# A change to a kernel

A Trainium2 kernel in raw Bass for eight cores. Each change is traced through the code before it is run; then its result is given, and at the end why.

## The reference

~~~python
import numpy as np
import jax
import jax.numpy as jnp
def _softmax(x, axis=-1):
    return jax.nn.softmax(x, axis=axis)
def _gelu(x):
    return jax.nn.gelu(x, approximate=True)
def _silu(x):
    return jax.nn.silu(x)
def _sigmoid(x):
    return jax.nn.sigmoid(x)
def _layernorm(x, axis=-1, eps=1e-05):
    m = jnp.mean(x, axis=axis, keepdims=True)
    v = jnp.var(x, axis=axis, keepdims=True)
    return (x - m) / jnp.sqrt(v + eps)
def _scatter_add(tgt, idx, src, axis=0):
    return tgt.at[idx].add(src)
def _segment_sum(src, seg, n):
    return jax.ops.segment_sum(src, seg, n)
kernel_name = 'mk_adj_resnorm_d1_adj_r2_efff45'
def setup_inputs(seed: int=0):
    np.random.seed(seed)
    _w = jnp.asarray
    def _rec_inputs():
        import jax
        import jax.numpy as jnp
        _gk = jax.random.key(seed)
        x = -0.000929 + 1 * jax.random.normal(jax.random.fold_in(_gk, 1), (8192, 64), jnp.float32)
        _w = (1.0 + jnp.arange(8192, dtype=jnp.float32)) ** (-0.5)
        _w = _w / _w.mean()
        _pij = jnp.clip(0.000488281 * _w[:, None] * _w[None, :], 0.0, 1.0)
        _a = jax.random.uniform(jax.random.fold_in(_gk, 2), (8192, 8192)) < _pij
        _af = _a.astype(jnp.float32)
        adj = _af
        return (x, adj)
    x, adj = _rec_inputs()
    def _L0_gnn_setup():
        import jax, jax.numpy as jnp
        import numpy as np
        N, D_IN, D_OUT = (8192, 64, 64)
        AVG_DEG = 32.0
        L2_EPS = 1e-12
        key = jax.random.key(seed)
        kx, ka, kw, kb = jax.random.split(key, 4)
        X = jax.random.normal(kx, (N, D_IN), dtype=jnp.float32)
        adj = (jax.random.uniform(ka, (N, N)) < AVG_DEG / N).astype(jnp.float32)
        bound = 1.0 / np.sqrt(2 * D_IN)
        W = jax.random.uniform(kw, (2 * D_IN, D_OUT), dtype=jnp.float32, minval=-bound, maxval=bound)
        b = jax.random.uniform(kb, (D_OUT,), dtype=jnp.float32, minval=-bound, maxval=bound)
        return {'X': X, 'adj': adj, 'W': W, 'b': b}
    _L0_gnn_all = _L0_gnn_setup()
    _L0_gnn_in = {k: v for k, v in _L0_gnn_all.items() if k in ('W', 'b')}
    del _L0_gnn_all
    return {'x': x, 'adj': adj, 'L0_gnn_W': _L0_gnn_in['W'], 'L0_gnn_b': _L0_gnn_in['b']}
def reference(x, adj, L0_gnn_W, L0_gnn_b):
    import jax
    import jax.numpy as jnp
    def _L0_gnn_ref(X, adj, W, b):
        import jax, jax.numpy as jnp
        import numpy as np
        N, D_IN, D_OUT = (8192, 64, 64)
        AVG_DEG = 32.0
        L2_EPS = 1e-12
        deg = jnp.clip(jnp.sum(adj, axis=1, keepdims=True) + 1.0, 1.0, None)
        h_neigh = (adj @ X + X) / deg
        concat = jnp.concatenate([X, h_neigh], axis=1)
        z = concat @ W + b
        out = jax.nn.relu(z)
        norm = jnp.linalg.norm(out, axis=1, keepdims=True)
        return out / jnp.maximum(norm, L2_EPS)
    x = _layernorm(x + _L0_gnn_ref(x, adj, L0_gnn_W, L0_gnn_b), axis=-1)
    return x
_drawn_inputs = setup_inputs
def setup_inputs(seed=0):
    import zlib
    import numpy as np
    out = dict(_drawn_inputs(seed))
    spreads = {}
    factors = {'L0_gnn_b': 3.586}
    for name, (base, spread) in spreads.items():
        noise = np.random.default_rng([zlib.crc32(name.encode()), seed]).standard_normal(out[name].shape)
        drawn = base * np.exp(spread * noise) if base else spread * noise
        out[name] = jnp.asarray(drawn.astype(out[name].dtype))
    for name, factor in factors.items():
        out[name] = (out[name] * factor).astype(out[name].dtype)
    return out
~~~

## The kernel

This version passes the check below.

~~~python
from contextlib import ExitStack
import numpy as np
import concourse.bass as bass
from concourse import mybir
CORES = 8
N = 8192
D = 64
P = 128
NB = N // P
OWN = NB // CORES
BANK = 512
L2_EPS = 1e-12
LN_EPS = 1e-5
GROUPS = (4, 3, 1)
STEPS = ((2,) * 32, (2,) * 32, (2, 2) + (4,) * 14 + (2, 2))
LAST = len(GROUPS) - 1
BASE = [sum(GROUPS[:g]) for g in range(len(GROUPS))]
X_PARTS = 8
PART = NB // X_PARTS
SLOTS = 28
SUM_CHUNKS = 2
SUM_STEPS = SUM_CHUNKS * STEPS[0][0]
FOLDS = SUM_STEPS.bit_length() - 1
HALVES = (slice(0, P // 2), slice(P // 2, P))
ADD_OWN_AT = 5
TRANSPOSE_OWN_AT, SELF_PART_AT = 5, 6
TURN_AT = (8, 11, 15, 18, 22, 25, 29, 32)
PRODUCT_AT = (10, 13, 17, 20, 24, 27, 31, 34)
START_LAST_AT = 45
NEIGHBOURS_AT = (None, 3, 1)
DEGREES_AT = (None, 3, 5)
ENDING_AT = 4
assert sum(GROUPS) == OWN and all(sum(s) == NB for s in STEPS) and max(GROUPS) * P <= BANK
assert GROUPS[LAST] == 1 and SLOTS % SUM_CHUNKS == 0 and PART * D <= BANK and OWN <= PART
F32 = mybir.dt.float32
ALU = mybir.AluOpType
ACT = mybir.ActivationFunctionType
class Chunk:
    def __init__(self, index, group, number, first, steps, at):
        self.index, self.group, self.number, self.first, self.steps = index, group, number, first, steps
        self.cols = GROUPS[group] * P
        self.width = steps * self.cols
        self.at = at
        self.slot = index % SLOTS
        self.landing = 16 * (index // SLOTS + 1)
def plan_chunks():
    chunks, at = [], 0
    for g, steps in enumerate(STEPS):
        for number, s in enumerate(steps):
            chunks.append(Chunk(len(chunks), g, number, sum(steps[:number]), s, at))
            at += chunks[-1].width
    return chunks
CHUNKS = plan_chunks()
SLOT_WIDTH = max(c.width for c in CHUNKS)
GROUP_END = [1 + max(c.index for c in CHUNKS if c.group == g) for g in range(len(GROUPS))]
SUMMED = GROUP_END[LAST - 1]
assert len(CHUNKS) - SLOTS <= SUMMED
HIDDEN_STEPS = ("DEG", "Z", "EPS_DEG", "M", "Y", "EPS_M", "STATS", "MOMENTS", "INV_STD", "SHIFT")
LAST_STEPS = ("DEG", "Z", "NORM_SQ", "EPS_DEG", "M", "Y", "EPS_M", "STATS", "MOMENTS", "INV_STD", "OUT")
def step(group, name):
    return group * len(HIDDEN_STEPS) + (LAST_STEPS if group == LAST else HIDDEN_STEPS).index(name) + 1
def gnn_resnorm(nc: bass.Bass, x, adj, params, out):
    with ExitStack() as ctx:
        def sb(name, shape):
            return ctx.enter_context(nc.sbuf_tensor(name, shape, F32))
        def ps(name, shape):
            return ctx.enter_context(nc.psum_tensor(name, shape, F32))
        def sem(name):
            return ctx.enter_context(nc.semaphore(name))
        ring = sb("ring", [P, SLOTS, SLOT_WIDTH])
        x_sb = sb("x_sb", [P, NB, D])
        identity = sb("identity", [P, P])
        ones = sb("ones", [P, 1])
        params_sb = sb("params_sb", [P, 2 * D])
        w_neigh = params_sb[:, 0:D]
        w_self_b = params_sb[0:D + 1, D:2 * D]
        w_neigh_pair = sb("w_neigh_pair", [P, 2 * D])
        sums = [sb(f"sums{g}", [P, SUM_STEPS * n * P]) for g, n in enumerate(GROUPS[:LAST])]
        x_pairs = sb("x_pairs", [P, PART // 2, P])
        xw = sb("xw", [P, NB, D + 1])
        xT = sb("xT", [D + 1, OWN, P])
        hT = [sb(f"hT{g}", [P, n * P]) for g, n in enumerate(GROUPS[:LAST])]
        z_self = sb("z_self", [P, OWN, D])
        deg = sb("deg", [P, OWN])
        eps_deg = sb("eps_deg", [P, OWN])
        z = sb("z", [P, OWN, D])
        relu = sb("relu", [P, OWN, D])
        square = sb("square", [P, OWN, D])
        norm_sq = sb("norm_sq", [P, OWN])
        norm = sb("norm", [P, OWN])
        m = sb("m", [P, OWN])
        eps_m = sb("eps_m", [P, OWN])
        y = sb("y", [P, OWN, D])
        stats = sb("stats", [P, OWN, nc.vector.BN_STATS_DIM])
        moments = sb("moments", [P, OWN, nc.vector.BN_AGGR_DIM])
        std = sb("std", [P, OWN])
        inv_std = sb("inv_std", [P, OWN])
        shift = sb("shift", [P, OWN])
        out_sb = sb("out_sb", [P, OWN, D])
        hT_ps = [ps(f"hT_ps{g}", [P, BANK]) for g in range(LAST)]
        z_self_ps = ps("z_self_ps", [P, OWN, D])
        zn_ps = [ps(f"zn_ps{g}", [P, BANK]) for g in range(LAST)]
        deg_ps = ps("deg_ps", [P, BANK])
        last_ps = ps("last_ps", [P, BANK])
        x_pairs_ps = last_ps
        xw_ps = z_self_ps
        xT_ps = [hT_ps[1][0:D, :], zn_ps[1][0:D, :]]
        x_landed = [sem(f"x_landed{i}") for i in range(X_PARTS)]
        params_landed = sem("params_landed")
        pair_made = sem("pair_made")
        consts_set = sem("consts_set")
        ones_set = sem("ones_set")
        chunk_landed = [sem(f"chunk_landed{s}") for s in range(SLOTS)]
        chunk_multiplied = sem("chunk_multiplied")
        chunk_summed = sem("chunk_summed")
        x_pairs_made = sem("x_pairs_made")
        x_pairs_copied = sem("x_pairs_copied")
        xw_made = sem("xw_made")
        xw_copied = sem("xw_copied")
        xT_made = sem("xT_made")
        xT_copied = sem("xT_copied")
        z_self_made = sem("z_self_made")
        z_self_copied = sem("z_self_copied")
        hT_copied = sem("hT_copied")
        sums_folded = sem("sums_folded")
        deg_made = sem("deg_made")
        zn_made = sem("zn_made")
        tail_step = sem("tail_step")
        relu_made = sem("relu_made")
        norm_sq_made = sem("norm_sq_made")
        norm_made = sem("norm_made")
        std_made = sem("std_made")
        out_made = sem("out_made")
        out_stored = sem("out_stored")
        CONSTS = 5
        OUTS = 2
        def own(g):
            return range(BASE[g], BASE[g] + GROUPS[g])
        def cols(g):
            return slice(BASE[g], BASE[g] + GROUPS[g])
        def zn(g, k):
            if g == LAST:
                return last_ps[:, 0:D]
            return zn_ps[g][:, (k - BASE[g]) * D:(k - BASE[g] + 1) * D]
        block = ctx.enter_context(nc.Block())
        @block.sync
        def _(sp):
            for c in CHUNKS:
                if c.group == 0 and c.first % PART == 0:
                    i = c.first // PART
                    blocks = slice(i * PART, (i + 1) * PART)
                    sp.dma_start(x_sb[:, blocks, :], x[:, blocks, :]).then_inc(x_landed[i], 16)
                if c.index >= SLOTS:
                    sp.wait_ge(chunk_multiplied, c.index - SLOTS + 1)
                    sp.wait_ge(chunk_summed, c.index - SLOTS + 1)
                src = adj[c.at * P:(c.at + c.width) * P].rearrange("(p n) -> p n", p=P)
                sp.dma_start(ring[:, c.slot, 0:c.width], src).then_inc(chunk_landed[c.slot], 16)
            sp.wait_ge(tail_step, step(LAST, "OUT"))
            sp.dma_start(out[:, cols(LAST), :], out_sb[:, cols(LAST), :]).then_inc(out_stored, 16)
            sp.wait_ge(out_stored, 16 * OUTS)
        @block.gpsimd
        def _(pool):
            pool.memset(identity[:, :], 0.0).then_inc(consts_set, 1)
            pool.memset(ones[:, :], 1.0).then_inc(consts_set, 1)
            pool.memset(xw[:, :, D:D + 1], 1.0).then_inc(consts_set, 1)
            pool.memset(w_neigh_pair[:, :], 0.0).then_inc(consts_set, 1)
            pool.wait_ge(consts_set, CONSTS - 1)
            pool.affine_select(out=identity[:, :], in_=identity[:, :], compare_op=ALU.not_equal, fill=1.0,
                               base=0, pattern=[[-1, P]], channel_multiplier=1).then_inc(consts_set, 1)
        @block.scalar
        def _(act):
            act.dma_start(params_sb[:, :], params).then_inc(params_landed, 16)
            act.wait_ge(consts_set, CONSTS)
            act.wait_ge(params_landed, 16)
            for half in HALVES:
                nc.scalar.activation(w_neigh_pair[half, half], w_neigh[half, :], ACT.Copy).then_inc(pair_made, 1)
            act.wait_ge(xT_made, 1)
            for h, half in enumerate(xT_ps):
                blocks = slice(h * OWN // 2, (h + 1) * OWN // 2)
                nc.scalar.activation(xT[0:D, blocks, :], half.rearrange("d (k p) -> d k p", p=P),
                                     ACT.Copy).then_inc(xT_copied, 1)
            act.wait_ge(z_self_made, 1)
            nc.scalar.activation(z_self[:, :, :], z_self_ps[:, :, :], ACT.Copy).then_inc(z_self_copied, 1)
            def copy_xw(part):
                act.wait_ge(x_pairs_made, part + 1)
                if part:
                    act.wait_ge(xw_made, part)
                nc.scalar.activation(x_pairs[:, :, :], x_pairs_ps.rearrange("p (i n) -> p i n", n=P),
                                     ACT.Copy).then_inc(x_pairs_copied, 1)
                act.wait_ge(xw_made, part + 1)
                nc.scalar.activation(xw[:, part * PART:(part + 1) * PART, 0:D], xw_ps[:, :, :],
                                     ACT.Copy).then_inc(xw_copied, 1)
            def copy_hT(g):
                act.wait_ge(chunk_multiplied, GROUP_END[g])
                nc.scalar.activation(hT[g][:, :], hT_ps[g][:, 0:GROUPS[g] * P], ACT.Copy).then_inc(hT_copied, 1)
            def make_relu(g):
                act.wait_ge(tail_step, step(g, "Z"))
                nc.scalar.activation(relu[:, cols(g), :], z[:, cols(g), :], ACT.Relu).then_inc(relu_made, 1)
            def make_norm(g):
                nc.scalar.activation(norm[:, cols(g)], norm_sq[:, cols(g)], ACT.Sqrt).then_inc(norm_made, 1)
            def make_std(g):
                act.wait_ge(tail_step, step(g, "MOMENTS"))
                for k in own(g):
                    last = nc.scalar.activation(std[:, k:k + 1], moments[:, k, 1:2], ACT.Sqrt, bias=eps_m[:, k:k + 1])
                last.then_inc(std_made, 1)
            for part in range(X_PARTS):
                copy_xw(part)
            for g in range(LAST):
                copy_hT(g)
                make_relu(g)
                act.wait_ge(relu_made, g + 1)
                for k in own(g):
                    last = nc.scalar.activation(square[:, k, :], relu[:, k, :], ACT.Square,
                                                accum_out=norm_sq[:, k:k + 1])
                last.then_inc(norm_sq_made, 1)
                act.wait_ge(norm_sq_made, g + 1)
                make_norm(g)
                make_std(g)
                act.wait_ge(tail_step, step(g, "SHIFT"))
                for k in own(g):
                    last = nc.scalar.activation(out_sb[:, k, :], y[:, k, :], ACT.Identity, bias=shift[:, k:k + 1],
                                                scale=inv_std[:, k:k + 1])
                last.then_inc(out_made, 1)
            act.wait_ge(out_made, LAST)
            act.dma_start(out[:, 0:BASE[LAST], :], out_sb[:, 0:BASE[LAST], :]).then_inc(out_stored, 16)
            make_relu(LAST)
            act.wait_ge(tail_step, step(LAST, "NORM_SQ"))
            make_norm(LAST)
            make_std(LAST)
        @block.vector
        def _(dve):
            def add_chunks(c):
                n, part, width = SUM_CHUNKS, sums[c.group], SUM_CHUNKS * c.width
                for i in range(n):
                    dve.wait_ge(chunk_landed[c.slot + i], CHUNKS[c.index + i].landing)
                src = ring[:, c.slot:c.slot + n, 0:c.width]
                if c.number < 2 * n:
                    half, to = width // 2, c.number // n
                    nc.vector.tensor_tensor(part[:, to * half:(to + 1) * half], src[:, 0, :], src[:, 1, :],
                                            ALU.add).then_inc(chunk_summed, n)
                else:
                    dve.wait_ge(chunk_summed, c.index)
                    to = part[:, :].rearrange("p (i c) -> p i c", i=n)
                    nc.vector.tensor_tensor(to, to, src, ALU.add).then_inc(chunk_summed, n)
            def fold_sums(g):
                for f in range(FOLDS):
                    width = (SUM_STEPS >> f + 1) * GROUPS[g] * P
                    if f == 0:
                        dve.wait_ge(chunk_summed, GROUP_END[g])
                    else:
                        dve.wait_ge(sums_folded, g * FOLDS + f)
                    nc.vector.tensor_tensor(sums[g][:, 0:width], sums[g][:, 0:width], sums[g][:, width:2 * width],
                                            ALU.add).then_inc(sums_folded, 1)
            def after(g, name):
                dve.wait_ge(tail_step, step(g, name))
            def take_degree(g):
                if g == LAST:
                    dve.wait_ge(chunk_multiplied, GROUP_END[LAST])
                    nc.vector.tensor_scalar(deg[:, cols(g)], last_ps[:, D:D + 1], 1.0, None,
                                            ALU.max).then_inc(tail_step, 1)
                else:
                    dve.wait_ge(deg_made, g + 1)
                    nc.vector.tensor_scalar(deg[:, cols(g)], deg_ps[:, 0:GROUPS[g]], 1.0, 1.0, ALU.add,
                                            ALU.max).then_inc(tail_step, 1)
            def linear(g):
                if g == 0:
                    dve.wait_ge(z_self_copied, 1)
                after(g, "DEG")
                if g < LAST:
                    dve.wait_ge(zn_made, g + 1)
                for k in own(g):
                    last = nc.vector.scalar_tensor_tensor(out=z[:, k, :], in0=z_self[:, k, :],
                                                          scalar=deg[:, k:k + 1], in1=zn(g, k),
                                                          op0=ALU.mult, op1=ALU.add)
                last.then_inc(tail_step, 1)
                if g == LAST:
                    after(g, "Z")
                    for k in own(g):
                        last = nc.vector.scalar_tensor_tensor(out=square[:, k, :], in0=z[:, k, :], scalar=0.0,
                                                              in1=z[:, k, :], op0=ALU.max, op1=ALU.mult,
                                                              accum_out=norm_sq[:, k:k + 1])
                    last.then_inc(tail_step, 1)
                nc.vector.tensor_scalar(eps_deg[:, cols(g)], deg[:, cols(g)], L2_EPS, None,
                                        ALU.mult).then_inc(tail_step, 1)
            def take_norm(g):
                after(g, "EPS_DEG")
                dve.wait_ge(norm_made, g + 1)
                nc.vector.tensor_tensor(m[:, cols(g)], norm[:, cols(g)], eps_deg[:, cols(g)],
                                        ALU.max).then_inc(tail_step, 1)
            def residual(g):
                dve.wait_ge(relu_made, g + 1)
                after(g, "M")
                for k in own(g):
                    last = nc.vector.scalar_tensor_tensor(out=y[:, k, :], in0=x_sb[:, k, :], scalar=m[:, k:k + 1],
                                                          in1=relu[:, k, :], op0=ALU.mult, op1=ALU.add)
                last.then_inc(tail_step, 1)
                nc.vector.scalar_tensor_tensor(out=eps_m[:, cols(g)], in0=m[:, cols(g)], scalar=LN_EPS,
                                               in1=m[:, cols(g)], op0=ALU.mult,
                                               op1=ALU.mult).then_inc(tail_step, 1)
            def take_stats(g):
                after(g, "Y")
                for k in own(g):
                    last = nc.vector.bn_stats(stats[:, k, :], y[:, k, :])
                last.then_inc(tail_step, 1)
            def take_moments(g):
                after(g, "STATS")
                for k in own(g):
                    last = nc.vector.bn_aggr(moments[:, k, :], stats[:, k, :])
                last.then_inc(tail_step, 1)
            def invert_std(g):
                dve.wait_ge(std_made, g + 1)
                nc.vector.reciprocal(inv_std[:, cols(g)], std[:, cols(g)]).then_inc(tail_step, 1)
            def normalise(g):
                after(g, "INV_STD")
                if g == LAST:
                    for k in own(g):
                        last = nc.vector.tensor_scalar(out_sb[:, k, :], y[:, k, :], moments[:, k, 0:1],
                                                       inv_std[:, k:k + 1], ALU.subtract, ALU.mult)
                    last.then_inc(tail_step, 1)
                else:
                    nc.vector.scalar_tensor_tensor(out=shift[:, cols(g)], in0=moments[:, cols(g), 0],
                                                   scalar=-1.0, in1=inv_std[:, cols(g)], op0=ALU.mult,
                                                   op1=ALU.mult).then_inc(tail_step, 1)
            ending = (take_degree, linear, take_norm, residual, take_stats, take_moments, invert_std, normalise)
            nc.vector.memset(xT[D:D + 1, :, :], 1.0).then_inc(ones_set, 1)
            for c in CHUNKS[0:SUMMED:SUM_CHUNKS]:
                add_chunks(c)
                if c.number + SUM_CHUNKS == len(STEPS[c.group]):
                    fold_sums(c.group)
                at = (c.number - ENDING_AT) // SUM_CHUNKS
                if c.group and 0 <= at < len(ending):
                    ending[at](c.group - 1)
            for g in (LAST - 1, LAST):
                for stage in ending:
                    stage(g)
        @block.tensor
        def _(pe):
            def multiply(c):
                g = c.group
                for s in range(c.steps):
                    half, j = s % 2, c.first + s
                    last = nc.tensor.matmul(hT_ps[g][half * D:(half + 1) * D, 0:c.cols], x_sb[:, j, :],
                                            ring[:, c.slot, s * c.cols:(s + 1) * c.cols],
                                            start=(j < 2), stop=False, skip_group_check=True)
                last.then_inc(chunk_multiplied, 1)
            def multiply_last(c):
                for s in range(c.steps):
                    j = c.first + s
                    for nodes in HALVES:
                        at = s * c.cols + nodes.start
                        last = nc.tensor.matmul(last_ps[nodes, 0:D + 1], ring[:, c.slot, at:at + P // 2], xw[:, j, :],
                                                start=False, stop=(j == NB - 1), skip_group_check=True)
                last.then_inc(chunk_multiplied, 1)
            def start_last():
                pe.wait_ge(xw_copied, X_PARTS)
                nc.tensor.matmul(last_ps[:, 0:D + 1], identity[:, :], xw[:, BASE[LAST], :], start=True, stop=False,
                                 skip_group_check=True)
            def turn_x(part):
                if part:
                    pe.wait_ge(x_pairs_copied, part)
                for i in range(PART // 2):
                    j = part * PART + 2 * i
                    last = nc.tensor.matmul(x_pairs_ps[:, i * P:(i + 1) * P],
                                            x_sb[:, j:j + 2, :].rearrange("p j d -> p (j d)"), identity[:, :],
                                            start=(i == 0), stop=True, skip_group_check=True)
                last.then_inc(x_pairs_made, 1)
            def make_xw(part):
                pe.wait_ge(x_pairs_copied, part + 1)
                if part:
                    pe.wait_ge(xw_copied, part)
                else:
                    pe.wait_ge(z_self_copied, 1)
                    pe.wait_ge(pair_made, len(HALVES))
                for i in range(PART // 2):
                    last = nc.tensor.matmul(xw_ps[:, 2 * i:2 * i + 2, :].rearrange("p j d -> p (j d)"),
                                            x_pairs[:, i, :], w_neigh_pair[:, :], start=(i == 0), stop=True,
                                            skip_group_check=True)
                last.then_inc(xw_made, 1)
            def add_own(g):
                for k in own(g):
                    at = (k - BASE[g]) * P
                    nc.tensor.matmul(hT_ps[g][0:D, at:at + P], x_sb[:, k, :], identity[:, :],
                                     start=False, stop=False, skip_group_check=True)
            def transpose_own():
                for k in range(OWN):
                    h, at = divmod(k, OWN // 2)
                    last = nc.tensor.matmul(xT_ps[h][:, at * P:(at + 1) * P], x_sb[:, k, :], identity[:, :],
                                            start=True, stop=True)
                last.then_inc(xT_made, 1)
            def self_part():
                pe.wait_ge(params_landed, 16)
                pe.wait_ge(ones_set, 1)
                pe.wait_ge(xT_copied, len(xT_ps))
                for k in range(OWN):
                    last = nc.tensor.matmul(z_self_ps[:, k, :], xT[:, k, :], w_self_b, start=(k == 0), stop=True,
                                            skip_group_check=True)
                last.then_inc(z_self_made, 1)
            def neighbour_part(g):
                pe.wait_ge(hT_copied, g + 1)
                for k in own(g):
                    for nodes in HALVES:
                        at = (k - BASE[g]) * P + nodes.start
                        last = nc.tensor.matmul(zn(g, k)[nodes, :], hT[g][:, at:at + P // 2], w_neigh,
                                                start=(k == BASE[g]), stop=True, skip_group_check=True)
                last.then_inc(zn_made, 1)
            def degrees(g):
                if g:
                    pe.wait_ge(tail_step, step(g - 1, "DEG"))
                pe.wait_ge(sums_folded, (g + 1) * FOLDS)
                for k in range(GROUPS[g]):
                    for nodes in HALVES:
                        at = k * P + nodes.start
                        last = nc.tensor.matmul(deg_ps[nodes, k:k + 1], sums[g][:, at:at + P // 2], ones[:, :],
                                                start=(k == 0), stop=True, skip_group_check=True)
                last.then_inc(deg_made, 1)
            def between(c):
                g = c.group
                if g < LAST and c.number == ADD_OWN_AT:
                    add_own(g)
                if c.index == TRANSPOSE_OWN_AT:
                    transpose_own()
                if c.index == SELF_PART_AT:
                    self_part()
                if c.number == NEIGHBOURS_AT[g]:
                    neighbour_part(g - 1)
                if c.number == DEGREES_AT[g]:
                    degrees(g - 1)
                if c.index in TURN_AT:
                    turn_x(TURN_AT.index(c.index))
                if c.index in PRODUCT_AT:
                    make_xw(PRODUCT_AT.index(c.index))
                if c.index == START_LAST_AT:
                    start_last()
            pe.wait_ge(consts_set, CONSTS)
            for c in CHUNKS:
                if c.group == 0 and c.first % PART == 0:
                    pe.wait_ge(x_landed[c.first // PART], 16)
                if c.group == 1 and c.number == 0:
                    pe.wait_ge(xT_copied, len(xT_ps))
                pe.wait_ge(chunk_landed[c.slot], c.landing)
                if c.group < LAST:
                    multiply(c)
                else:
                    multiply_last(c)
                between(c)
def build_program():
    nc = bass.Bass("TRN2", target_bir_lowering=False)
    x = nc.dram_tensor("x", [P, NB, D], F32, kind="ExternalInput").ap()
    adj = nc.dram_tensor("adj", [OWN * P * N], F32, kind="ExternalInput").ap()
    params = nc.dram_tensor("params", [P, 2 * D], F32, kind="ExternalInput").ap()
    out = nc.dram_tensor("out", [P, OWN, D], F32, kind="ExternalOutput").ap()
    gnn_resnorm(nc, x, adj, params, out)
    return nc
def kernel(x, adj, L0_gnn_W, L0_gnn_b):
    from concourse.bass_utils import run_bass_kernel_spmd
    x, adj, w, b = (np.asarray(a) for a in (x, adj, L0_gnn_W, L0_gnn_b))
    params = np.zeros((P, 2 * D), w.dtype)
    params[0:D, 0:D] = params[D:2 * D, 0:D] = w[D:2 * D]
    params[0:D, D:2 * D], params[D, D:2 * D] = w[0:D], b
    in_maps = []
    for core in range(CORES):
        first = core * OWN * P
        x_core = np.roll(x, -first, axis=0).reshape(NB, P, D).transpose(1, 0, 2)
        rows = np.roll(adj[first:first + OWN * P], -first, axis=1).reshape(OWN, P, NB, P)
        flat = []
        for c in CHUNKS:
            part = rows[BASE[c.group]:BASE[c.group] + GROUPS[c.group], :, c.first:c.first + c.steps]
            flat.append(part.transpose(3, 2, 0, 1).reshape(-1))
        in_maps.append({"x": np.ascontiguousarray(x_core), "adj": np.concatenate(flat), "params": params})
    r = run_bass_kernel_spmd(build_program(), in_maps, core_ids=list(range(CORES)))
    return np.concatenate([r.results[core]["out"].transpose(1, 0, 2).reshape(OWN * P, D) for core in range(CORES)])
~~~

## The check

Each version is built for the chip and then run in the instruction-level simulator with its race detector on. The run must end, and the outputs must be finite and agree with the reference within bounds. A version can fail by a data race, a semaphore race, a deadlock, NaN or inf, wrong values, a read of memory that it has not written, or a refusal by the build. The simulator fills memory that was never written with NaN and refuses most reads of bytes that still belong to an earlier tile. The race detector takes semaphore waits and drains, with what follows from them, as order. Queue order serves between TensorE's matmuls and transposes, except in the row-tile case below; on another engine it does not order a compute instruction's write after an earlier compute instruction's read, whatever the distance. It also counts as data races, when nothing orders them, two engines on one PSUM bank and 32-partition quadrant, reads included; two matmuls from different row tiles of one tiling mode into one bank and quadrant; and two Pool instructions in which different Q7 cores both read or both write the same 16 partitions, the cores being counted from each operand's start partition. A wait on an engine's compute instruction covers its earlier compute instructions. Most reads of SBUF or PSUM bytes last written under another tensor's name are refused, padding included.

## Change 1, to the kernel above

~~~diff
--- before.py
+++ after.py
@@ -12,26 +12,25 @@
 L2_EPS = 1e-12
 LN_EPS = 1e-5
 GROUPS = (4, 3, 1)
-STEPS = ((2,) * 32, (2,) * 32, (2, 2) + (4,) * 14 + (2, 2))
+STEPS = ((4,) * 16, (4,) * 16, (2, 2) + (4,) * 14 + (2, 2))
 LAST = len(GROUPS) - 1
 BASE = [sum(GROUPS[:g]) for g in range(len(GROUPS))]
 X_PARTS = 8
 PART = NB // X_PARTS
-SLOTS = 28
-SUM_CHUNKS = 2
-SUM_STEPS = SUM_CHUNKS * STEPS[0][0]
+SLOTS = 14
+SUM_STEPS = STEPS[0][0]
 FOLDS = SUM_STEPS.bit_length() - 1
 HALVES = (slice(0, P // 2), slice(P // 2, P))
-ADD_OWN_AT = 5
-TRANSPOSE_OWN_AT, SELF_PART_AT = 5, 6
-TURN_AT = (8, 11, 15, 18, 22, 25, 29, 32)
-PRODUCT_AT = (10, 13, 17, 20, 24, 27, 31, 34)
-START_LAST_AT = 45
-NEIGHBOURS_AT = (None, 3, 1)
-DEGREES_AT = (None, 3, 5)
+ADD_OWN_AT = 2
+TRANSPOSE_OWN_AT, SELF_PART_AT = 2, 3
+TURN_AT = (4, 5, 7, 9, 11, 12, 14, 16)
+PRODUCT_AT = (5, 6, 8, 10, 12, 13, 15, 17)
+START_LAST_AT = 23
+NEIGHBOURS_AT = (None, 1, 1)
+DEGREES_AT = (None, 2, 5)
 ENDING_AT = 4
 assert sum(GROUPS) == OWN and all(sum(s) == NB for s in STEPS) and max(GROUPS) * P <= BANK
-assert GROUPS[LAST] == 1 and SLOTS % SUM_CHUNKS == 0 and PART * D <= BANK and OWN <= PART
+assert GROUPS[LAST] == 1 and PART * D <= BANK and OWN <= PART
 F32 = mybir.dt.float32
 ALU = mybir.AluOpType
 ACT = mybir.ActivationFunctionType
@@ -54,7 +53,6 @@
 SLOT_WIDTH = max(c.width for c in CHUNKS)
 GROUP_END = [1 + max(c.index for c in CHUNKS if c.group == g) for g in range(len(GROUPS))]
 SUMMED = GROUP_END[LAST - 1]
-assert len(CHUNKS) - SLOTS <= SUMMED
 HIDDEN_STEPS = ("DEG", "Z", "EPS_DEG", "M", "Y", "EPS_M", "STATS", "MOMENTS", "INV_STD", "SHIFT")
 LAST_STEPS = ("DEG", "Z", "NORM_SQ", "EPS_DEG", "M", "Y", "EPS_M", "STATS", "MOMENTS", "INV_STD", "OUT")
 def step(group, name):
@@ -152,7 +150,7 @@
                     sp.dma_start(x_sb[:, blocks, :], x[:, blocks, :]).then_inc(x_landed[i], 16)
                 if c.index >= SLOTS:
                     sp.wait_ge(chunk_multiplied, c.index - SLOTS + 1)
-                    sp.wait_ge(chunk_summed, c.index - SLOTS + 1)
+                    sp.wait_ge(chunk_summed, min(c.index - SLOTS + 1, SUMMED))
                 src = adj[c.at * P:(c.at + c.width) * P].rearrange("(p n) -> p n", p=P)
                 sp.dma_start(ring[:, c.slot, 0:c.width], src).then_inc(chunk_landed[c.slot], 16)
             sp.wait_ge(tail_step, step(LAST, "OUT"))
@@ -229,19 +227,16 @@
             make_std(LAST)
         @block.vector
         def _(dve):
-            def add_chunks(c):
-                n, part, width = SUM_CHUNKS, sums[c.group], SUM_CHUNKS * c.width
-                for i in range(n):
-                    dve.wait_ge(chunk_landed[c.slot + i], CHUNKS[c.index + i].landing)
-                src = ring[:, c.slot:c.slot + n, 0:c.width]
-                if c.number < 2 * n:
-                    half, to = width // 2, c.number // n
-                    nc.vector.tensor_tensor(part[:, to * half:(to + 1) * half], src[:, 0, :], src[:, 1, :],
-                                            ALU.add).then_inc(chunk_summed, n)
+            def add_chunk(c):
+                part, half = sums[c.group], c.width // 2
+                dve.wait_ge(chunk_landed[c.slot], c.landing)
+                src = ring[:, c.slot, 0:c.width]
+                if c.number < 2:
+                    to = part[:, c.number * half:(c.number + 1) * half]
+                    nc.vector.tensor_tensor(to, src[:, 0:half], src[:, half:c.width], ALU.add).then_inc(chunk_summed, 1)
                 else:
                     dve.wait_ge(chunk_summed, c.index)
-                    to = part[:, :].rearrange("p (i c) -> p i c", i=n)
-                    nc.vector.tensor_tensor(to, to, src, ALU.add).then_inc(chunk_summed, n)
+                    nc.vector.tensor_tensor(part[:, :], part[:, :], src, ALU.add).then_inc(chunk_summed, 1)
             def fold_sums(g):
                 for f in range(FOLDS):
                     width = (SUM_STEPS >> f + 1) * GROUPS[g] * P
@@ -323,11 +318,11 @@
                                                    op1=ALU.mult).then_inc(tail_step, 1)
             ending = (take_degree, linear, take_norm, residual, take_stats, take_moments, invert_std, normalise)
             nc.vector.memset(xT[D:D + 1, :, :], 1.0).then_inc(ones_set, 1)
-            for c in CHUNKS[0:SUMMED:SUM_CHUNKS]:
-                add_chunks(c)
-                if c.number + SUM_CHUNKS == len(STEPS[c.group]):
+            for c in CHUNKS[0:SUMMED]:
+                add_chunk(c)
+                if c.number + 1 == len(STEPS[c.group]):
                     fold_sums(c.group)
-                at = (c.number - ENDING_AT) // SUM_CHUNKS
+                at = c.number - ENDING_AT
                 if c.group and 0 <= at < len(ending):
                     ending[at](c.group - 1)
             for g in (LAST - 1, LAST):
~~~

### Trace

1. The hunks, in order.
 - Constants: `STEPS` for groups 0 and 1 goes from 32 chunks of 2 to 16 chunks of 4. `SLOTS` goes from 28 to 14, `SUM_STEPS` becomes 4, `FOLDS` is derived from it, and every PE schedule index is changed (`TURN_AT`, `PRODUCT_AT`, `NEIGHBOURS_AT` and others).
 - Asserts: the `SLOTS % SUM_CHUNKS` term and the `len(CHUNKS) - SLOTS <= SUMMED` line are dropped.
 - SP: the wait on `chunk_summed` is capped by `min(..., SUMMED)`.
 - DVE: `add_chunks` becomes `add_chunk`, which touches `ring`, `sums`, `chunk_landed` and `chunk_summed`.
 - DVE loop: stride 1, with the fold condition and `at` adjusted.

2. Shapes. Group 0 has indices 0..15, cols 512, width 2048. Group 1 has indices 16..31, cols 384, width 1536. Group 2 has indices 32..49. `SLOT_WIDTH` is 2048, so the ring takes 14*2048*4 = 114688 bytes per partition, and it took 28*1024*4 = 114688 before. `sums0` stays 4*512 = 2048 columns and `sums1` 4*384 = 1536. Space is unchanged.

3. Does the SP cap let a live slot be overwritten? Chunk 14 waits for `chunk_multiplied` 1 and `chunk_summed` 1, and it reuses slot 0. Chunk 45 waits for 32 and 32. Chunk 46 reuses slot 4, held by chunk 32; it waits for `chunk_multiplied` 33 and `chunk_summed` 32. Chunk 32 belongs to group 2, which only PE reads, so 33 covers its reader. Chunk 49 waits for 36 and 32. Without the cap, 33 would never arrive, since DVE increments 32 times. The cap closes this.

4. Landing counts. Slot 0 carries chunks 0, 14, 28 and 42 with thresholds 16, 32, 48 and 64. Each DMA starts after PE has multiplied the former occupant, and PE waited for that landing. Two DMAs are never in flight on one slot semaphore.

5. DVE sums. Chunk 0 writes `part[:, 0:1024]` from the ring's 0:1024 plus 1024:2048. Chunk 1 writes `part[:, 1024:2048]`. Chunk 2 executes `dve.wait_ge(chunk_summed, c.index)` with 2, so both halves are complete. Chunk 15 waits for 15. In group 1, chunks 16 and 17 write 768 columns each of `sums1`, and chunk 18 waits for 18. The operands are fp32 SBUF, starting at partition 0, with equal shapes. Columns still mean step modulo 4, with nodes inside.

6. Folds. `4 .bit_length() - 1` is 2. In group 0, f=0 waits for `chunk_summed` 16 and adds 1024 columns; f=1 waits for `sums_folded` 1 and adds 512. Group 1 waits for 32 and then 3. `degrees` waits for 2 and 4. These agree.

7. DVE endings inside group 1: `at = c.number - 4` runs 0..7 at chunks 20..27. `take_degree(0)` needs `deg_made` 1, issued by PE after chunk 18. SP needs DVE sums only 14 chunks back, so PE can reach chunk 18 without that ending.

8. Does `turn_x` read `x_sb` before it lands? PE waits for `x_landed[i]` at chunk 2i. Parts 0..7 are turned at 4, 5, 7, 9, 11, 12, 14 and 16, while the landings were awaited at 0, 2, 4, 6, 8, 10, 12 and 14. All are covered. `transpose_own` at 2 and `add_own` use blocks 0..7, which are part 0.

9. `turn_x(1)` now precedes `make_xw(0)`, both at index 5. Does that lose `x_pairs` or stall? `turn_x(1)` waits for `x_pairs_copied` 1, and ACT gives it in `copy_xw(0)` before it waits on `xw_made` 1. The second copy into `x_pairs` waits for `xw_made` 1. Then `make_xw(0)` runs. At 12, `turn_x(5)` precedes `make_xw(4)` in the same way. Neither loses data nor stalls.

10. `self_part` at 3 waits for `xT_copied` 2, given by ACT after `xT_made`. `make_xw(0)` waits for `z_self_copied`, which ACT issues before any `copy_xw`. Good. The PSUM banks shared by `x_pairs_ps` and `xw_ps` are guarded by these counts.

11. Now the group boundary. `NEIGHBOURS_AT[1]` is 1, so chunk number 1 of group 1 has index 17. `PRODUCT_AT[7]` is also 17. In `between`, the test `if c.number == NEIGHBOURS_AT[g]: neighbour_part(g - 1)` stands above `if c.index in PRODUCT_AT: make_xw(...)`. PE therefore issues `pe.wait_ge(hT_copied, 1)` before it issues `make_xw(7)`.

12. Who raises `hT_copied` to 1? Only `copy_hT(0)` on ACT, which comes after `for part in range(X_PARTS): copy_xw(part)`. The last trip waits for `x_pairs_made` 8, met by `turn_x(7)` at index 16, and copies. Then `act.wait_ge(xw_made, part + 1)` needs 8. After index 15, `xw_made` stands at 7, because products are issued at 5, 6, 8, 10, 12, 13, 15 and 17. The eighth increment sits behind PE's wait on `hT_copied`.

13. Could another instruction break the cycle? `xw_made` is incremented only in `make_xw`, and `hT_copied` only in `copy_hT`. PE cannot pass a wait in its own stream, and ACT is strict FIFO by the Trainium skill's PSUM page. PE waits on ACT and ACT waits on PE. With the old constants, number 3 of group 1 was index 35 and the last product was at 34, so the product came first.

14. Later places: `START_LAST_AT` 23 needs `xw_copied` 8, and `degrees(0)` at 18 needs the folds. Neither is reached.

15. Weighing: ring reuse, sums, folds and x landings all close, and no race was found before chunk 17. The cycle at index 17 holds on every schedule: PE at `hT_copied >= 1`, ACT at `xw_made >= 8`, with DVE and SP then starving. The forecast is that the run does not end.

Verdict before the run: it deadlocks (chance of passing: 2 in 100).

### Result

The version deadlocked.

~~~text
DeadlockException: Deadlock detected!
simulate(): machine quiescent with 5 timeline(s) still parked — deadlock:
  Core 0: ACT waits for PE, PE waits for ACT.
  Core 0: ACT is stuck at I-238 (EventSemaphore, just before kernel.py:189): xw_made (Sem130) is 7 and must be >= 8. PE I-696 (Matmult, kernel.py:370) would add 1, but comes 14 instructions after I-682, where PE is stuck.
  Core 0: PE is stuck at I-682 (EventSemaphore, just before kernel.py:398): hT_copied (Sem136) is 0 and must be >= 1. ACT I-241 (Activation, kernel.py:193) would add 1, but comes 3 instructions after I-238, where ACT is stuck; 1 more instruction would add to it.
  Core 0: PL is stuck at I-956 (EventSemaphore, just after kernel.py:166): barrier_Pool_Activation_PE_DVE_SP_gather (Sem96) is 0 and must be >= 4. ACT I-947 (Drain, just after kernel.py:202) would add 1, but comes 50 instructions after I-238, where ACT is stuck; 3 more instructions would add to it.
  Core 0: SP is stuck at I-122 (EventSemaphore, just before kernel.py:155): chunk_multiplied (Sem126) is 18 and must be >= 19. PE I-701 (Matmult, kernel.py:337) would add 1, but comes 19 instructions after I-682, where PE is stuck; 31 more instructions would add to it.
  Core 0: DVE is stuck at I-353 (EventSemaphore, just before kernel.py:258): deg_made (Sem138) is 0 and must be >= 1. PE I-713 (Matmult, kernel.py:408) would add 1, but comes 31 instructions after I-682, where PE is stuck; 1 more instruction would add to it.
~~~

## Trying a fix

Steps 11 to 13 found this cycle. PE I-682 is the `hT_copied` wait of `neighbour_part(0)` at chunk 17; ACT I-238 is the `xw_made >= 8` wait in `copy_xw(7)`. I-696, the end of `make_xw(7)`, must therefore precede the wait, so `NEIGHBOURS_AT[1]` moves to 2.

~~~diff
--- before.py
+++ after.py
@@ -27,5 +27,5 @@
 PRODUCT_AT = (5, 6, 8, 10, 12, 13, 15, 17)
 START_LAST_AT = 23
-NEIGHBOURS_AT = (None, 1, 1)
+NEIGHBOURS_AT = (None, 2, 1)
 DEGREES_AT = (None, 2, 5)
 ENDING_AT = 4
~~~

`make_xw(7)` at chunk 17 now precedes `neighbour_part(0)` at 18, so ACT can reach `copy_hT(0)`. `degrees(0)` follows at 18, and DVE needs both only at chunks 20 and 21. `start_last` at 23 and `neighbour_part(1)` at 33 follow the last product. No space or count total changes. The remaining risk is a race that the early stop hid; ring reuse and the shared banks appear guarded. Chance of passing: 93 in 100.

The patched version passed the check.

The run confirms that moving `neighbour_part(0)` behind `make_xw(7)` ends the stall and that the race the forecast allowed for did not show; the patched version was not run on a chip. The patch cures the fault and adds no wait. It gives up one chunk of earliness: `neighbour_part(0)` follows chunk 18 instead of 17. No other printed index needs mending: `NEIGHBOURS_AT[2]` falls at chunk 33.

## Why change 1 failed

The rule comes from the code: PE and ACT each run their own stream in order, so a wait cannot be met by an increment that lies behind it in its own stream, nor by one on another engine that depends on something behind it. Before the change the last product stood at chunk 34 and `neighbour_part(0)` at 32 + 3 = 35, which protected these lines. A chip would be harmed too: the Trainium skill's page "Debugging Trainium Hangs" names unsatisfiable semaphore waits as a cause of hangs (not run).

The trace in hindsight. The forecast was right. Two side remarks are inexact, and neither bears on the deadlock. Step 1 says that every PE schedule index is changed, but the last entries of `NEIGHBOURS_AT` (1) and `DEGREES_AT` (5) stay. Step 5 says that columns mean step modulo 4, but the first two chunks of a group do not follow that: chunk 0 adds steps 0 and 2 into the first column block and 1 and 3 into the second, and chunk 1 fills the other two blocks with steps 4 and 6, and 5 and 7. The folds add all four blocks, so the degree is the same. Steps 11 to 13 decided it. Step 9's question about `turn_x` ahead of `make_xw` at one index is settled for the check by the patched version, which keeps `TURN_AT` and `PRODUCT_AT`. The same pass settles, for the check, the capped SP wait of step 3, the landing counts of step 4 and the folds of step 6.

To carry over. When hand-placed schedule indices are rescaled, list all the events of each engine in issue order, those on one index in the order the dispatch function tests them. Then check that no wait's producer depends, directly or through other engines, on something that the waiting engine issues after that wait.
